# A change to a kernel

A Trainium2 kernel in raw Bass. Each change is traced through the code before it is run; then its result is given, and at the end why.

## The inputs

From the reference program:

~~~python
kernel_name = 'mk_xattn_ffn_d1_seqx_r4_c6ec25'
~~~

The reference program's inputs, by name, type and shape:

~~~text
x: float32 [16, 128, 256]
ctx_1024: float32 [16, 128, 256]
L0_xattn_wqg: float32 [256]
L0_xattn_bqg: float32 [256]
L0_xattn_wkg: float32 [256]
L0_xattn_bkg: float32 [256]
L0_xattn_wvg: float32 [256]
L0_xattn_bvg: float32 [256]
L0_xattn_wql: float32 [256]
L0_xattn_bql: float32 [256]
L0_xattn_wkl: float32 [256]
L0_xattn_bkl: float32 [256]
L0_xattn_wvl: float32 [256]
L0_xattn_bvl: float32 [256]
L0_xattn_wp: float32 [256]
L0_xattn_bp: float32 [256]
L0_ffn_gate_w: float32 [256, 8]
L0_ffn_w1: float32 [8, 256, 1024]
L0_ffn_b1: float32 [8, 1024]
L0_ffn_w2: float32 [8, 1024, 256]
L0_ffn_b2: float32 [8, 256]
~~~

## The kernel

This version passes the check below. Parts that the changes do not touch are left out, as marked.

~~~python
from contextlib import ExitStack
import concourse.bass as bass
from concourse import mybir
ALU = mybir.AluOpType
ACT = mybir.ActivationFunctionType
AX = mybir.AxisListType
F32 = mybir.dt.float32
I32 = mybir.dt.int32
BF16 = mybir.dt.bfloat16
F16 = mybir.dt.float16
P = 128
EPS = 1e-5
BIG = 3.0e38
PARAMS = 20
def after(eng, sem, value):
    if value > 0:
        eng.wait_ge(sem, value)
def xattn_moe_kernel(nc, x, ctx_in, ctx_t, qk_rows, vcol, bias9, gate, w1, b1x, w2, out):
    T, _, D = x.shape
    E = w1.shape[0]
    C = D // P
    F = w1.shape[2] // C
    FC = F // P
    NH = 4
    HD = D // NH
    TOKENS = T * P
    NB = 2 * TOKENS // P + E - 1
    ROWS = TOKENS + P
    SCALE = float(D) ** -0.5
    XSCALE = 256.0
    WSCALE = 2.0 ** 14
    NV = 4
    xn_dram = nc.dram_tensor("xn_rows", (ROWS, D + E), F32, kind="Internal").ap()
    with ExitStack() as ctx:
        def sb(name, shape, dt=F32):
            return ctx.enter_context(nc.sbuf_tensor(name, shape, dt))
        def sem(name):
            return ctx.enter_context(nc.semaphore(name))
        PIECE = 1024
        HALF = 2 * PIECE
        SLOT = 4 * PIECE
        SPARE = E
        W = sb("W", [P, E + 1, SLOT])
# ... lines 44 to 51 left out
        wscale = sb("wscale", [P, 2, E])
        y_unscale = sb("y_unscale", [P, E])
        y_scale = sb("y_scale", [P, E])
        B1, HUN, HSC, PICK = 0, FC, FC + 1, FC + 2
        EXPP = sb("EXPP", [P, E, PARAMS])
        slot_par = sb("slot_par", [P, E + 1, PARAMS])
        XP = sb("XP", [P, 3, PARAMS])
        XR = sb("XR", [P, 2 * HALF])
        X = XR[:, 0:T * D].rearrange("p (t d) -> p t d", t=T)
        XS = XR[:, :].rearrange("p (n x) -> p n x", n=2)
        XW = [XS[:, n, :].bitcast(F16).rearrange("p (c r f) -> p c r f", c=C, r=2) for n in range(2)]
        def carver(whole):
            used = [0]
            def piece(*shape):
                n = 1
                for s in shape:
                    n *= s
                a = whole[:, used[0]:used[0] + n]
                used[0] += n
                names = "abcd"[:len(shape)]
                return a.rearrange(f"p ({' '.join(names)}) -> p {' '.join(names)}", **dict(zip(names, shape)))
            return piece
# ... lines 74 to 77 left out
        CX = early(NV, D)
# ... lines 79 to 81 left out
        shared = sb("shared", [P, 7648])
        att = carver(shared)
        KW = att(2, D)
        KB = att(2, D)
# ... lines 86 to 88 left out
        pr = att(2, 4, HD)
        aT = att(C, P)
        vT = att(NV, NH, P)
        rows = shared[0:1, 2 * 2 * D:2 * 2 * D + 8 * D]
        rout = carver(shared)
        mask = rout(2, T * E)
        mk = [mask[:, n, :].rearrange("p (t e) -> p t e", e=E) for n in range(2)]
# ... lines 96 to 105 left out
        gt, gtc, eqr, eqm = [pairs[:, n, :].rearrange("p (a b) -> p a b", b=E) for n in range(4)]
        crossed = rout(NB, E - 1)
        XG = rout(3, D + E)
        XT = rout(2 * C * P)[:, :].bitcast(F16).rearrange("p (n r c t) -> p n r c t", n=2, r=2, c=C)
# ... lines 110 to 112 left out
        Y = rout(2, D)
        iotaBX = shared[:, 6400:6400 + NB * T].bitcast(F16).rearrange("p (b t) -> p b t", b=NB)
        scale_row = shared[0:1, 7024:7024 + P]
        late = carver(XR)
        ohB = late(NB * T)[:, :].bitcast(F16).rearrange("p (b t) -> p b t", b=NB)
        ohR = late(T * P)[:, :].bitcast(F16).rearrange("p (t s) -> p t s", s=P)
        ident = sb("ident", [P, P])
        ones = sb("ones", [P, P], BF16)
        ones32 = sb("ones32", [P, P])
        notri = sb("notri", [P, P], BF16)
        ones3 = sb("ones3", [3, P], BF16)
        B2 = sb("B2", [3, E + 1, D], BF16)
        B2s = sb("B2s", [3, E + 1, D], BF16)
        GW = sb("GW", [P, C, E])
        vcols = sb("vcols", [P, 2 * NH + C])
        half = sb("half", [P, 1])
# ... lines 129 to 140 left out
        iotaB128 = sb("iotaB128", [P, NB])
        iotaR = sb("iotaR", [P, P], F16)
        eyeE = sb("eyeE", [P, E, E])
        tokid = sb("tokid", [P, 2, T])
        slotno = sb("slotno", [P, 1])
        segm = sb("segm", [P, E, T])
        m12 = sb("m12", [P, 2, T])
# ... lines 148 to 151 left out
        slot_f = sb("slot_f", [P, 2 * T])
        blk_h = sb("blk_h", [P, 2 * T], F16)
        cnt_i = sb("cnt_i", [P, E], I32)
        cnt_blk = sb("cnt_blk", [P, E], I32)
        key = sb("key", [P, E])
        rank = sb("rank", [P, E])
        permf = sb("permf", [P, E + 1])
        perm = sb("perm", [P, E + 1], I32)
        offs = sb("offs", [P, E])
        ends = sb("ends", [P, E])
        endr = sb("endr", [P, E])
        step_e = sb("step_e", [P, E])
        slot_of = sb("slot_of", [P, NB])
        wslot = sb("wslot", [P, NB], I32)
# ... lines 166 to 170 left out
        ps = [ctx.enter_context(nc.psum_tensor(f"bank{n}", [P, 512], F32)) for n in range(8)]
        pS = [ps[n][:, 0:4 * HD].rearrange("p (c g e) -> p c g e", c=C, g=2) for n in range(2)]
        ex = [ps[n][:, 4 * HD:8 * HD].rearrange("p (a e) -> p a e", e=HD) for n in range(2)]
        QW = ps[2][:, :].rearrange("p (g d) -> p g d", g=2)
        QB = ps[3][:, :].rearrange("p (g d) -> p g d", g=2)
# ... lines 176 to 181 left out
        pGram = ps[7][:, :].rearrange("p (e f) -> p e f", f=P)
        pGram2 = [ps[n][:, 0:P] for n in range(4)]
        pSum = ps[7][:, 0:3 * E]
        pTok = ps[4][:, 0:NB]
# ... lines 186 to 190 left out
        vt_in = [sem(f"vt_in{n}") for n in range(NV)]
        rows_in, v_in, g_in, b1_in, bias_in = (sem("rows_in"), sem("v_in"), sem("g_in"), sem("b1_in"), sem("bias_in"))
        w_in = [sem(f"w_in{n}") for n in range(4)]
        bias_cut, bias_placed = sem("bias_cut"), sem("bias_placed")
        w1s_in = [sem(f"w1s_in{n}") for n in range(2)]
        par_in = [sem(f"par_in{n}") for n in range(3)]
        zero_out = sem("zero_out")
        xn_out = [sem(f"xn_out{n}") for n in range(NV)]
        x1_out = sem("x1_out")
        filled, made, eye_step = sem("filled"), sem("made"), sem("eye_step")
        spread, kc_ok, wp_ok = sem("spread"), sem("kc_ok"), sem("wp_ok")
        b1sq_ok, gram_ok, diag_ok, trace_ok = sem("b1sq_ok"), sem("gram_ok"), sem("diag_ok"), sem("trace_ok")
        gram2_ok, trace2_ok = sem("gram2_ok"), sem("trace2_ok")
        wsum_mm, scale_step, scale1_ok = sem("wsum_mm"), sem("scale_step"), sem("scale1_ok")
        wsum2_mm, scale2_step, scale2_ok = sem("wsum2_mm"), sem("scale2_step"), sem("scale2_ok")
        st1a, st1, rs1a, rs1_ok = sem("st1a"), sem("st1"), sem("rs1a"), sem("rs1_ok")
# ... lines 207 to 210 left out
        xn_ok, xt_ok, xts_ok, l_ok = sem("xn_ok"), sem("xt_ok"), sem("xts_ok"), sem("l_ok")
        route = sem("route")
        gap_ok, gate_exp, mask_ok, rank_ok = sem("gap_ok"), sem("gate_exp"), sem("mask_ok"), sem("rank_ok")
        ohb_ok, ohr_ok, table_mm, tok_ok = sem("ohb_ok"), sem("ohr_ok"), sem("table_mm"), sem("tok_ok")
        perm_ok, wslot_ok, comb_ok, comb_out = sem("perm_ok"), sem("wslot_ok"), sem("comb_ok"), sem("comb_out")
        comb_step, den_ok = sem("comb_step"), sem("den_ok")
        high_ok, low_ok, param_ok, b2_ok = sem("high_ok"), sem("low_ok"), sem("param_ok"), sem("b2_ok")
# ... lines 218 to 224 left out
        FIRST, LAST = -2, T + 4
        CONVERTED = 4 * E
        MADE = 10
        FETCH = (0, 1, 2, 4, 5, 6, 8, 9, 10, 11, 12, 13, 14, 15, 16, 17)
        PRODUCT = (3, 4, 5, 7, 8, 9, 11, 12)
        SUMS1 = 14
        def rs1_calls(t):
            return 1 if t == 0 else 2 + t // 4
        def piece(slot, n, part=None):
            at = n * PIECE
            if part is None:
                return W[:, slot, at:at + PIECE]
            return Wh[:, slot, 2 * at + part * PIECE:2 * at + (part + 1) * PIECE]
        def whole(a):
            return a.rearrange("p a x -> p (a x)")
        def params_of(b):
            return slot_par[:, SPARE, :] if b < 4 else XP[:, b % 3, :]
        def par_uses(b):
            return (b - 4) // 3 + 1
        block = ctx.enter_context(nc.Block())
        @block.sync
        def _(sp):
            def load_x(a, b, n):
                sp.dma_start(X[:, a:b, :], x[a:b].rearrange("t p d -> p t d")).then_inc(x_in[n], 16)
            def load_ctx(t):
                sp.dma_start(CX[:, t % NV, :], ctx_in[t]).then_inc(c_in[t % NV], 16)
            def load_vt(t):
                sp.dma_start(vT[:, t % NV].rearrange("p h n -> p (h n)"), ctx_t[t]).then_inc(vt_in[t % NV], 16)
# ... lines 253 to 260 left out
            load_vt(1)
            load_ctx(3)
            sp.wait_ge(bias_cut, 5)
            for r in range(3):
                sp.dma_start(B2[r:r + 1, :, :], bias_part[:, r, :]).then_inc(bias_placed, 16)
            load_vt(2)
            sp.wait_ge(filled, 5)
# ... lines 268 to 315 left out
        def _(pool):
# ... lines 317 to 332 left out
            def attention(i):
# ... lines 334 to 345 left out
                if 0 <= t < T:
                    pool.wait_ge(c_in[t % NV], 16 * (t // NV + 1))
                    if t == 0:
                        pool.wait_ge(kc_ok, 1)
                    after(pool, s_ok, t - 1)
                    c = CX[:, t % NV, :].rearrange("p (o d) -> p o d", o=1).broadcast_to([P, 2, D])
                    pool.tensor_tensor(k[:, t % 2], c, KW, ALU.mult).then_inc(kmul, 1)
                    if t == 0:
                        factors(0, 1)
                        pool.wait_ge(kc_ok, 2)
                    pool.wait_ge(kmul, t + 1)
                    pool.tensor_tensor(k[:, t % 2], k[:, t % 2], KB, ALU.add).then_inc(k_ok, 1)
                for at, a, b in ((-2, 1, 4), (1, 4, 8), (5, 8, 12), (9, 12, 16)):
# ... lines 359 to 361 left out
            def factors(a, b):
                calls[0] += 1
                inv = rs1[:, a:b]
                pool.wait_ge(st1, b)
                pool.tensor_tensor(inv, mv1[:, a:b, 1:2].rearrange("p t o -> p (t o)"),
                                   eps[:, :].broadcast_to([P, b - a]), ALU.add).then_inc(rs1a, 1)
                pool.wait_ge(rs1a, calls[0])
                pool.tensor_tensor(inv, inv, half[:, :].broadcast_to([P, b - a]), ALU.pow).then_inc(rs1_ok, 1)
# ... lines 370 to 414 left out
                                            bounds_check=ROWS - 1, oob_is_err=True).then_inc(added, 16)
        @block.scalar
        def _(act):
            act.dma_start(rows, qk_rows).then_inc(rows_in, 16)
            for n, to in enumerate((KW, KB)):
                act.wait_ge(spread, n + 1)
                act.activation(to.rearrange("p g d -> p (g d)"), ps[n][:, :], ACT.Copy).then_inc(kc_ok, 1)
            act.wait_ge(v_in, 16)
            act.activation(vcols[:, 2 * NH:], vcols[:, 2 * NH:], ACT.Copy, scale=2.0).then_inc(wp_ok, 1)
            for i in range(FIRST, LAST):
# ... lines 425 to 454 left out
            def square_sums(e):
                act.wait_ge(gram2_ok, e + 1)
                act.activation(pGram2[e % 4], pGram2[e % 4], ACT.Relu, accum_out=wsq[:, 2 * E + e:2 * E + e + 1])\
                   .then_inc(trace2_ok, 1)
            def high(n, src, dst, scales):
                act.activation(whole(piece(dst, n, 0)), whole(piece(src, n)), ACT.Copy,
                               scale=scales).then_inc(high_ok, 1)
            def params(src, dst):
                act.activation(slot_par[:, dst, :], EXPP[:, src, :], ACT.Copy).then_inc(param_ok, 1)
            def biases(src, dst):
                act.activation(B2s[:, dst, :], B2[:, src, :], ACT.Copy, scale=y_scale[0:3, src]).then_inc(b2_ok, 1)
            for e in range(2):
                square_sums(e)
            act.wait_ge(gap_ok, 1)
            act.activation(ew, sel, ACT.Exp).then_inc(gate_exp, 1)
            act.wait_ge(gate_exp, 1)
            act.activation(idle[:, :], sel[:, 0:1], ACT.Gelu).then_inc(gelu_set, 1)
            for e in range(2, 4):
                square_sums(e)
            act.wait_ge(comb_ok, 1)
            act.dma_start(xn_dram[0:TOKENS, D:D + E].rearrange("(t p) e -> p t e", p=P), comb).then_inc(comb_out, 16)
            act.wait_ge(scale1_ok, 3)
            act.wait_ge(perm_ok, 1)
            act.wait_ge(bias_placed, 16 * 3)
            for n in range(NV):
                act.wait_ge(xn_out[n], 16 * (T // NV))
            held = {"src": bass.ds(act.value_load(perm[0:1, 1:2], min_val=0, max_val=E - 1), 1)}
            spare_slot = slice(SPARE, SPARE + 1)
            for n in range(2):
                high(n, held["src"], spare_slot, wscale[:, 0, held["src"]])
            for e in range(4, E):
                square_sums(e)
            for i in range(-1, NB + 1):
                b = i + 1
                if b < NB:
                    act.wait_ge(gt_ok, b + 1)
                    after(act, h_ok, 2 * (b - 1))
                    act.activation(XT[:, b % 2, 0], pGT, ACT.Copy, scale=XSCALE).then_inc(xh_ok, 1)
                if i == -1:
                    act.wait_ge(scale2_ok, 3)
                    params(held["src"], spare_slot)
                    for n in range(2, 4):
                        high(n, held["src"], spare_slot, wscale[:, 1, held["src"]])
                    biases(held["src"], spare_slot)
                if 0 <= i < CONVERTED - 4:
                    u, g = i % 4, i // 4
                    if u == 0:
                        held["dst"] = held["src"]
                        held["src"] = bass.ds(act.value_load(perm[0:1, g + 2:g + 3], min_val=0, max_val=E - 1), 1)
                    act.wait_ge(low_ok, i + 1)
                    high(u, held["src"], held["dst"], wscale[:, u // 2, held["src"]])
                    if u == 0:
                        params(held["src"], held["dst"])
# ... lines 508 to 530 left out
        def _(dve):
            def col(a):
                return a.rearrange("p (e o) -> p e o", o=1).broadcast_to([P, E, E])
            def stats(t):
                dve.bn_stats(st6[:, 0, t % 2, :], X[:, t, :]).then_inc(st1a, 1)
            def aggregate(t):
                dve.wait_ge(st1a, t + 1)
                dve.bn_aggr(mv1[:, t, :], st6[:, 0, t % 2, :]).then_inc(st1, 1)
            def traces(r):
                dve.wait_ge(gram_ok, 4 * (r + 1))
                dve.tensor_tensor(gsq, pGram, ident[:, :].rearrange("p (o f) -> p o f", o=1).broadcast_to([P, 4, P]),
                                  ALU.mult).then_inc(diag_ok, 1)
                dve.wait_ge(diag_ok, r + 1)
                dve.tensor_reduce(wsq[:, 4 * r:4 * r + 4], gsq, AX.X, ALU.add).then_inc(trace_ok, 1)
# ... lines 545 to 549 left out
            dve.memset(ident[:, :], 0.0).then_inc(filled, 1)
            dve.memset(notri[:, :], 0.0).then_inc(filled, 1)
            dve.memset(ones[:, :], 1.0).then_inc(filled, 1)
            dve.memset(ones3[:, :], 1.0).then_inc(filled, 1)
            dve.memset(segm[:, :, 1:T], 1.0).then_inc(filled, 1)
            dve.memset(segm[:, :, 0:1], 0.0).then_inc(filled, 1)
            dve.wait_ge(x_in[0], 16)
            stats(0)
            aggregate(0)
            dve.wait_ge(bias_in, 16)
# ... lines 560 to 568 left out
            def power_of(cols, step, first):
                bits = wpow2[:, cols]
                dve.tensor_scalar(bits, wsum[:, cols].bitcast(I32), 0x7F800000, 1, ALU.bitwise_and, ALU.arith_shift_right)\
                   .then_inc(step, 1)
                dve.wait_ge(step, first + 1)
                dve.tensor_scalar(bits, bits, -1.0, float(0x5F000000), ALU.mult, ALU.add).then_inc(step, 1)
                dve.wait_ge(step, first + 2)
                dve.tensor_scalar(bits, bits, 0x7F800000, None, ALU.bitwise_and).then_inc(step, 1)
                dve.wait_ge(step, first + 3)
                dve.tensor_scalar(winv[:, cols], bits, -1.0, float(0x7F000000), ALU.mult, ALU.add).then_inc(step, 1)
            up, down = wpow2[:, :].bitcast(F32), winv[:, :].bitcast(F32)
            def scales_of_first():
                dve.wait_ge(wsum_mm, 1)
                dve.tensor_scalar(wsum[:, 0:2 * E], pSum[:, 0:2 * E], 1e-30, None, ALU.max).then_inc(scale_step, 1)
                dve.wait_ge(scale_step, 1)
                dve.scalar_tensor_tensor(out=wsum[:, E:2 * E], in0=wsum[:, 0:E], scalar=float(D), in1=wsum[:, E:2 * E],
                                         op0=ALU.mult, op1=ALU.add).then_inc(scale_step, 1)
                dve.wait_ge(scale_step, 2)
                power_of(slice(0, 2 * E), scale_step, 2)
                dve.tensor_scalar(wscale[:, 0, :], up[:, 0:E], WSCALE, None, ALU.mult).then_inc(scale1_ok, 1)
                dve.tensor_scalar(EXPP[:, :, HSC], up[:, E:2 * E], WSCALE, None, ALU.mult).then_inc(scale1_ok, 1)
                dve.wait_ge(scale_step, 6)
                dve.tensor_scalar(EXPP[:, :, HUN], down[:, 0:E], 1.0 / (WSCALE * XSCALE), None, ALU.mult)\
                   .then_inc(scale1_ok, 1)
            def scales_of_second():
                dve.wait_ge(wsum2_mm, 1)
                dve.tensor_scalar(wsum[:, 2 * E:], pSum[:, 2 * E:], 1e-30, None, ALU.max).then_inc(scale2_step, 1)
                dve.wait_ge(scale2_step, 1)
                power_of(slice(2 * E, 3 * E), scale2_step, 1)
                dve.tensor_scalar(wscale[:, 1, :], up[:, 2 * E:], WSCALE, None, ALU.mult).then_inc(scale2_ok, 1)
                dve.scalar_tensor_tensor(out=y_scale[:, :], in0=up[:, 2 * E:], scalar=WSCALE * WSCALE,
                                         in1=up[:, E:2 * E], op0=ALU.mult, op1=ALU.mult).then_inc(scale2_ok, 1)
                dve.wait_ge(scale2_step, 5)
                dve.scalar_tensor_tensor(out=y_unscale[:, :], in0=down[:, 2 * E:], scalar=1.0 / (WSCALE * WSCALE),
                                         in1=down[:, E:2 * E], op0=ALU.mult, op1=ALU.mult).then_inc(scale2_step, 1)
                dve.wait_ge(scale2_step, 6)
                dve.tensor_tensor(EXPP[:, :, PICK:PICK + E], eyeE[:, :, :], col(y_unscale[:, :]), ALU.mult)\
                   .then_inc(scale2_ok, 1)
# ... lines 607 to 611 left out
            for i in range(FIRST, LAST):
# ... lines 613 to 617 left out
                                      negate=True).then_inc(max_ok, 1)
                tq, ts = i + 2, i + 6
                if tq < T:
                    dve.wait_ge(rs1_ok, rs1_calls(tq))
                    dve.wait_ge(spread, 4)
                    after(dve, q_ok, tq)
                    dve.scalar_tensor_tensor(out=qu, in0=X[:, tq:tq + 1, :].broadcast_to([P, 2, D]),
                                             scalar=mv1[:, tq, 0:1], in1=QW,
# ... lines 626 to 630 left out
                if tq < T:
                    after(dve, s_ok, tq - 1)
                    dve.wait_ge(qmul, tq + 1)
                    dve.scalar_tensor_tensor(out=q[:, tq % 2], in0=qu, scalar=rs1[:, tq:tq + 1],
                                             in1=QB, op0=ALU.mult, op1=ALU.add).then_inc(q_ok, 1)
                if ts < T:
                    aggregate(ts)
                if i - 1 in PRODUCT and PRODUCT.index(i - 1) % 4 == 3:
                    traces(PRODUCT.index(i - 1) // 4)
                if i == T:
                    scales_of_first()
                if i == 3:
                    dve.wait_ge(b1_in, 16)
# ... lines 644 to 671 left out
            def chain(ins):
                ins.then_inc(route, 1)
                steps[0] += 1
                dve.wait_ge(route, steps[0])
            def beside(ins):
                ins.then_inc(route, 1)
                steps[0] += 1
            def over_e(a):
                return a.rearrange("p (t o) -> p t o", o=1).broadcast_to([P, T, E])
            def row(a):
                return a.rearrange("p (o e) -> p o e", o=1).broadcast_to([P, E, E])
# ... lines 683 to 733 left out
            dve.wait_ge(x1_out, 16 * T)
            for n in range(NV):
                dve.wait_ge(xn_out[n], 16 * (T // NV))
            dve.tensor_tensor(ohB, iotaBX, blk_h[:, :].rearrange("p (o t) -> p o t", o=1).broadcast_to([P, NB, N2]),
                              ALU.is_equal).then_inc(ohb_ok, 1)
            for t in range(N2):
                dve.tensor_scalar(ohR[:, t, :], iotaR[:, :], slot_f[:, t:t + 1], tokens[:, t:t + 1],
                                  ALU.is_equal, ALU.mult).then_inc(ohr_ok, 1)
            dve.wait_ge(table_mm, N2)
            chain(dve.tensor_scalar(tv[:, :], pTok, 0.0, slotno[:, 0:1], ALU.is_ge, ALU.mult))
            dve.scalar_tensor_tensor(out=row_of[:, :], in0=pTok, scalar=float(TOKENS), in1=tv[:, :],
                                     op0=ALU.add, op1=ALU.add).then_inc(tok_ok, 1)
            def low(n, src, dst, scales):
                dve.scalar_tensor_tensor(out=whole(piece(dst, n, 1)), in0=whole(piece(src, n)), scalar=scales,
                                         in1=whole(piece(dst, n, 0)), op0=ALU.mult, op1=ALU.subtract).then_inc(low_ok, 1)
            held = {"src": bass.ds(dve.value_load(perm[0:1, 1:2], min_val=0, max_val=E - 1), 1)}
            spare_slot = slice(SPARE, SPARE + 1)
            for n in range(2):
                dve.wait_ge(high_ok, n + 1)
                low(n, held["src"], spare_slot, wscale[:, 0, held["src"]])
            def by_rank(a):
                return a.rearrange("p (o j) -> p o j", o=1).broadcast_to([P, NB, E - 1])
            chain(dve.tensor_tensor(ends[:, :], offs[:, :], cnt_blk[:, :], ALU.add))
            beside(dve.tensor_tensor(eqm, eqr, row(ends[:, :]), ALU.mult))
            chain(dve.tensor_tensor(step_e[:, 0:E - 1], permf[:, 1:E], permf[:, 0:E - 1], ALU.subtract))
            chain(dve.tensor_reduce(endr[:, :], eqm, AX.X, ALU.add))
            chain(dve.tensor_tensor(crossed, iotaB128[:, :].rearrange("p (b o) -> p b o", o=1).broadcast_to([P, NB, E - 1]),
                                    by_rank(endr[:, 0:E - 1]), ALU.is_ge))
            chain(dve.tensor_tensor(crossed, crossed, by_rank(step_e[:, 0:E - 1]), ALU.mult))
            chain(dve.tensor_reduce(slot_of[:, :], crossed, AX.X, ALU.add))
            dve.tensor_scalar(wslot[:, :], slot_of[:, :], float(SPARE), None, ALU.add).then_inc(wslot_ok, 1)
            for i in range(-1, NB + 1):
                b = i + 1
                if b < NB:
                    dve.wait_ge(xh_ok, b + 1)
                    after(dve, h_ok, 2 * (b - 1))
                    dve.scalar_tensor_tensor(out=XT[:, b % 2, 1], in0=pGT, scalar=XSCALE, in1=XT[:, b % 2, 0],
                                             op0=ALU.mult, op1=ALU.subtract).then_inc(gts_ok, 1)
                if i == -1:
                    scales_of_second()
                    for n in range(2, 4):
                        dve.wait_ge(high_ok, n + 1)
                        low(n, held["src"], spare_slot, wscale[:, 1, held["src"]])
                b = i
                converting = 0 <= i < CONVERTED - 4
                if converting and i % 4 == 0:
                    held["dst"] = held["src"]
                    held["src"] = bass.ds(dve.value_load(perm[0:1, i // 4 + 2:i // 4 + 3], min_val=0, max_val=E - 1), 1)
                if 0 <= b < NB:
                    n, par = b % 2, params_of(b)
                    if b >= 4:
                        dve.wait_ge(par_in[b % 3], 16 * par_uses(b))
                    for m in range(2):
# ... lines 787 to 798 left out
                            dve.tensor_tensor(picks[:, n, :], XG[:, b % 3, D:D + E], par[:, PICK:PICK + E], ALU.mult)\
                               .then_inc(pick_ok, 1)
                        if m == 0 and converting:
                            dve.wait_ge(high_ok, i + 5)
                            low(i % 4, held["src"], held["dst"], wscale[:, (i % 4) // 2, held["src"]])
                    dve.wait_ge(pick_ok, b + 1)
                    dve.tensor_reduce(w_of[:, b:b + 1], picks[:, n, :], AX.X, ALU.add).then_inc(got_w, 1)
                    for m in range(2):
# ... lines 807 to 812 left out
        def _(pe):
            def squares(to, w):
                pe.wait_ge(w_in[w % 4], 16 * (w // 4 + 1))
                for j in range(2 * PIECE // P):
                    at = (w // E) * HALF + j * P
                    cols = Wtop[:, w % E, at:at + P, 1:2].rearrange("p x o -> p (x o)")
                    mm = pe.matmul(to, cols, cols, start=(j == 0), stop=(j == 2 * PIECE // P - 1))
                return mm
            def squares_of_second(e):
                after(pe, trace2_ok, e - 3)
                squares(pGram2[e % 4], E + e).then_inc(gram2_ok, 1)
            pe.wait_ge(filled, 2)
            pe.wait_ge(rows_in, 16)
            for n, (by, first) in enumerate(((ones32[0:1, :], 4), (ones32[0:1, :], 6), (scale_row, 0),
                                             (scale_row, 2))):
                pe.matmul(ps[n][:, :], by, rows[:, first * D:(first + 2) * D], start=True, stop=True).then_inc(spread, 1)
            pe.wait_ge(made, 1)
            for i in range(FIRST, LAST):
                t = i + 1
                if 0 <= t < T:
                    n = t % 2
# ... lines 834 to 863 left out
                    w = PRODUCT.index(i)
                    after(pe, trace_ok, w // 4)
                    squares(pGram[:, w % 4, :], w).then_inc(gram_ok, 1)
                if i == SUMS1:
                    pe.wait_ge(trace_ok, 2)
                    pe.wait_ge(b1sq_ok, 2)
                    pe.matmul(pSum[:, 0:2 * E], ones32[:, :], wsq[:, 0:2 * E], start=True, stop=True).then_inc(wsum_mm, 1)
# ... lines 871 to 890 left out
            by_expert = chosen[:, :].rearrange("p (t e) -> p e t", e=E)
            pe.matmul(pBack, notri[:, :], by_expert, start=True, stop=True)
            pe.matmul(pCount, ones[:, :], by_expert, start=True, stop=True).then_inc(rank_ok, 1)
            for e in range(2, 5):
                squares_of_second(e)
            pe.wait_ge(ohb_ok, 1)
            for t in range(2 * T):
                pe.wait_ge(ohr_ok, t + 1)
                pe.matmul(pTok, ohR[:, t, :], ohB[:, :, t], start=(t == 0), stop=(t == 2 * T - 1)).then_inc(table_mm, 1)
            for e in range(5, E):
                squares_of_second(e)
            pe.wait_ge(trace2_ok, E)
            pe.matmul(pSum[:, 2 * E:], ones32[:, :], wsq[:, 2 * E:], start=True, stop=True).then_inc(wsum2_mm, 1)
            for i in range(-1, NB + 1):
                b = i + 1
                if b < NB:
                    pe.wait_ge(xg_ok[b % 3], 16 * (b // 3 + 1))
# ... lines 908 to 952 left out
def kernel(**inputs):
# ... lines 954 to 959 left out
    T, N, D = x.shape
    att = {s: _np.asarray(inputs[f"L0_xattn_{s}"]) for s in
           ("wqg", "bqg", "wkg", "bkg", "wvg", "bvg", "wql", "bql", "wkl", "bkl", "wvl", "bvl", "wp", "bp")}
    w1, w2 = _np.asarray(inputs["L0_ffn_w1"]), _np.asarray(inputs["L0_ffn_w2"])
    b1, b2, gate = (_np.asarray(inputs[f"L0_ffn_{s}"]) for s in ("b1", "b2", "gate_w"))
    E, _, F = w1.shape
    def by_head(a, b):
        return _np.concatenate([a.reshape(4, D // 4).T, b.reshape(4, D // 4).T], axis=0)
    per_head = ctx.reshape(T, N, 4, D // 4).transpose(0, 3, 2, 1)
    b1x = _np.zeros((N, E, 20), b1.dtype)
    b1x[:, :, 0:F // N] = b1.reshape(E, F // N, N).transpose(2, 0, 1)
    laid = {
        "x": x,
        "ctx": ctx,
        "ctx_t": _np.concatenate([per_head, per_head], axis=1).reshape(T, N, 4 * N),
        "qk_rows": _np.concatenate([att[s] for s in ("wqg", "wql", "bqg", "bql", "wkg", "wkl", "bkg", "bkl")])[None, :],
        "vcol": _np.concatenate([by_head(att["wvg"], att["wvl"]), by_head(att["bvg"], att["bvl"]),
                                 att["wp"].reshape(D // N, N).T], axis=1),
        "bias9": _np.concatenate([b2, att["bp"][None, :]], axis=0),
# ... lines 979 to 985 left out
    for name, a in laid.items():
        a = _np.ascontiguousarray(a)
        arrays[f"in_{name}"] = a
        args.append(nc.dram_tensor(f"in_{name}", a.shape, _mybir.dt.from_np(a.dtype), kind="ExternalInput").ap())
    args.append(nc.dram_tensor("out_0", (T * N + N, D), _mybir.dt.float32, kind="ExternalOutput").ap())
# ... lines 991 to 994 left out
~~~

## The check

Each version is built for the chip and then run in the instruction-level simulator with its race detector on. The run must end, and the outputs must be finite and agree with the reference within bounds. A version can fail by a data race, a semaphore race, a deadlock, NaN or inf, wrong values, a read of memory that it has not written, or a refusal by the build. The simulator fills memory that was never written with NaN and refuses most reads of bytes that still belong to an earlier tile.

## Change 1, to the kernel above

~~~diff
--- before.py
+++ after.py
@@ -15,7 +15,7 @@
 def after(eng, sem, value):
     if value > 0:
         eng.wait_ge(sem, value)
-def xattn_moe_kernel(nc, x, ctx_in, ctx_t, qk_rows, vcol, bias9, gate, w1, b1x, w2, out):
+def xattn_moe_kernel(nc, x, ctx_in, ctx_t, q_rows, ck, vcol, bias9, gate, w1, b1x, w2, out):
     T, _, D = x.shape
     E = w1.shape[0]
     C = D // P
@@ -89,7 +89,7 @@
         pr = att(2, 4, HD)
         aT = att(C, P)
         vT = att(NV, NH, P)
-        rows = shared[0:1, 2 * 2 * D:2 * 2 * D + 8 * D]
+        rows = shared[0:1, 2 * 2 * D:2 * 2 * D + 4 * D]
         rout = carver(shared)
         mask = rout(2, T * E)
         mk = [mask[:, n, :].rearrange("p (t e) -> p t e", e=E) for n in range(2)]
@@ -115,14 +115,15 @@
         scale_row = shared[0:1, 7024:7024 + P]
         late = carver(XR)
         ohB = late(NB * T)[:, :].bitcast(F16).rearrange("p (b t) -> p b t", b=NB)
+        V = late(NB * T)[:, :].bitcast(F16).rearrange("p (b t) -> p b t", b=NB)
         ohR = late(T * P)[:, :].bitcast(F16).rearrange("p (t s) -> p t s", s=P)
         ident = sb("ident", [P, P])
         ones = sb("ones", [P, P], BF16)
         ones32 = sb("ones32", [P, P])
         notri = sb("notri", [P, P], BF16)
-        ones3 = sb("ones3", [3, P], BF16)
-        B2 = sb("B2", [3, E + 1, D], BF16)
-        B2s = sb("B2s", [3, E + 1, D], BF16)
+        ones3 = sb("ones3", [P, P], BF16)
+        B2 = sb("B2", [P, E + 1, D], BF16)
+        B2s = sb("B2s", [P, E + 1, D], BF16)
         GW = sb("GW", [P, C, E])
         vcols = sb("vcols", [P, 2 * NH + C])
         half = sb("half", [P, 1])
@@ -141,7 +142,7 @@
         iotaB128 = sb("iotaB128", [P, NB])
         iotaR = sb("iotaR", [P, P], F16)
         eyeE = sb("eyeE", [P, E, E])
-        tokid = sb("tokid", [P, 2, T])
+        tokid = sb("tokid", [P, 2, T], F16)
         slotno = sb("slotno", [P, 1])
         segm = sb("segm", [P, E, T])
         m12 = sb("m12", [P, 2, T])
@@ -191,14 +192,15 @@
         vt_in = [sem(f"vt_in{n}") for n in range(NV)]
         rows_in, v_in, g_in, b1_in, bias_in = (sem("rows_in"), sem("v_in"), sem("g_in"), sem("b1_in"), sem("bias_in"))
         w_in = [sem(f"w_in{n}") for n in range(4)]
-        bias_cut, bias_placed = sem("bias_cut"), sem("bias_placed")
+        bias_cut, bias_placed, bias_zero = sem("bias_cut"), sem("bias_placed"), sem("bias_zero")
         w1s_in = [sem(f"w1s_in{n}") for n in range(2)]
         par_in = [sem(f"par_in{n}") for n in range(3)]
         zero_out = sem("zero_out")
         xn_out = [sem(f"xn_out{n}") for n in range(NV)]
         x1_out = sem("x1_out")
         filled, made, eye_step = sem("filled"), sem("made"), sem("eye_step")
-        spread, kc_ok, wp_ok = sem("spread"), sem("kc_ok"), sem("wp_ok")
+        spread, wp_ok = sem("spread"), sem("wp_ok")
+        kw_in, kb_in = sem("kw_in"), sem("kb_in")
         b1sq_ok, gram_ok, diag_ok, trace_ok = sem("b1sq_ok"), sem("gram_ok"), sem("diag_ok"), sem("trace_ok")
         gram2_ok, trace2_ok = sem("gram2_ok"), sem("trace2_ok")
         wsum_mm, scale_step, scale1_ok = sem("wsum_mm"), sem("scale_step"), sem("scale1_ok")
@@ -211,7 +213,7 @@
         xn_ok, xt_ok, xts_ok, l_ok = sem("xn_ok"), sem("xt_ok"), sem("xts_ok"), sem("l_ok")
         route = sem("route")
         gap_ok, gate_exp, mask_ok, rank_ok = sem("gap_ok"), sem("gate_exp"), sem("mask_ok"), sem("rank_ok")
-        ohb_ok, ohr_ok, table_mm, tok_ok = sem("ohb_ok"), sem("ohr_ok"), sem("table_mm"), sem("tok_ok")
+        v_ok, ohr_ok, table_mm, tok_ok = sem("v_ok"), sem("ohr_ok"), sem("table_mm"), sem("tok_ok")
         perm_ok, wslot_ok, comb_ok, comb_out = sem("perm_ok"), sem("wslot_ok"), sem("comb_ok"), sem("comb_out")
         comb_step, den_ok = sem("comb_step"), sem("den_ok")
         high_ok, low_ok, param_ok, b2_ok = sem("high_ok"), sem("low_ok"), sem("param_ok"), sem("b2_ok")
@@ -225,7 +227,7 @@
         FIRST, LAST = -2, T + 4
         CONVERTED = 4 * E
         MADE = 10
-        FETCH = (0, 1, 2, 4, 5, 6, 8, 9, 10, 11, 12, 13, 14, 15, 16, 17)
+        FETCH = (0, 1, 2, 4, 5, 6, 8, 9, 10, 12, 13, 14, 15, 16, 17, 18)
         PRODUCT = (3, 4, 5, 7, 8, 9, 11, 12)
         SUMS1 = 14
         def rs1_calls(t):
@@ -261,6 +263,7 @@
             load_vt(1)
             load_ctx(3)
             sp.wait_ge(bias_cut, 5)
+            sp.wait_ge(bias_zero, 3)
             for r in range(3):
                 sp.dma_start(B2[r:r + 1, :, :], bias_part[:, r, :]).then_inc(bias_placed, 16)
             load_vt(2)
@@ -346,13 +349,13 @@
                 if 0 <= t < T:
                     pool.wait_ge(c_in[t % NV], 16 * (t // NV + 1))
                     if t == 0:
-                        pool.wait_ge(kc_ok, 1)
+                        factors(0, 1)
+                        pool.wait_ge(kw_in, 16)
                     after(pool, s_ok, t - 1)
                     c = CX[:, t % NV, :].rearrange("p (o d) -> p o d", o=1).broadcast_to([P, 2, D])
                     pool.tensor_tensor(k[:, t % 2], c, KW, ALU.mult).then_inc(kmul, 1)
                     if t == 0:
-                        factors(0, 1)
-                        pool.wait_ge(kc_ok, 2)
+                        pool.wait_ge(kb_in, 16)
                     pool.wait_ge(kmul, t + 1)
                     pool.tensor_tensor(k[:, t % 2], k[:, t % 2], KB, ALU.add).then_inc(k_ok, 1)
                 for at, a, b in ((-2, 1, 4), (1, 4, 8), (5, 8, 12), (9, 12, 16)):
@@ -415,10 +418,9 @@
                                             bounds_check=ROWS - 1, oob_is_err=True).then_inc(added, 16)
         @block.scalar
         def _(act):
-            act.dma_start(rows, qk_rows).then_inc(rows_in, 16)
-            for n, to in enumerate((KW, KB)):
-                act.wait_ge(spread, n + 1)
-                act.activation(to.rearrange("p g d -> p (g d)"), ps[n][:, :], ACT.Copy).then_inc(kc_ok, 1)
+            act.dma_start(rows, q_rows).then_inc(rows_in, 16)
+            act.dma_start(KW.rearrange("p g d -> p (g d)"), ck[:, 0:2 * D]).then_inc(kw_in, 16)
+            act.dma_start(KB.rearrange("p g d -> p (g d)"), ck[:, 2 * D:4 * D]).then_inc(kb_in, 16)
             act.wait_ge(v_in, 16)
             act.activation(vcols[:, 2 * NH:], vcols[:, 2 * NH:], ACT.Copy, scale=2.0).then_inc(wp_ok, 1)
             for i in range(FIRST, LAST):
@@ -462,46 +464,46 @@
             def params(src, dst):
                 act.activation(slot_par[:, dst, :], EXPP[:, src, :], ACT.Copy).then_inc(param_ok, 1)
             def biases(src, dst):
-                act.activation(B2s[:, dst, :], B2[:, src, :], ACT.Copy, scale=y_scale[0:3, src]).then_inc(b2_ok, 1)
+                act.activation(B2s[0:3, dst, :], B2[0:3, src, :], ACT.Copy, scale=y_scale[0:3, src]).then_inc(b2_ok, 1)
             for e in range(2):
                 square_sums(e)
             act.wait_ge(gap_ok, 1)
             act.activation(ew, sel, ACT.Exp).then_inc(gate_exp, 1)
             act.wait_ge(gate_exp, 1)
             act.activation(idle[:, :], sel[:, 0:1], ACT.Gelu).then_inc(gelu_set, 1)
-            for e in range(2, 4):
+            for e in range(2, 5):
                 square_sums(e)
             act.wait_ge(comb_ok, 1)
             act.dma_start(xn_dram[0:TOKENS, D:D + E].rearrange("(t p) e -> p t e", p=P), comb).then_inc(comb_out, 16)
             act.wait_ge(scale1_ok, 3)
             act.wait_ge(perm_ok, 1)
             act.wait_ge(bias_placed, 16 * 3)
+            act.wait_ge(bias_zero, 3)
             for n in range(NV):
                 act.wait_ge(xn_out[n], 16 * (T // NV))
             held = {"src": bass.ds(act.value_load(perm[0:1, 1:2], min_val=0, max_val=E - 1), 1)}
             spare_slot = slice(SPARE, SPARE + 1)
             for n in range(2):
                 high(n, held["src"], spare_slot, wscale[:, 0, held["src"]])
-            for e in range(4, E):
+            for e in range(5, E):
                 square_sums(e)
+            act.wait_ge(scale2_ok, 3)
+            params(held["src"], spare_slot)
+            for n in range(2, 4):
+                high(n, held["src"], spare_slot, wscale[:, 1, held["src"]])
+            biases(held["src"], spare_slot)
             for i in range(-1, NB + 1):
                 b = i + 1
                 if b < NB:
                     act.wait_ge(gt_ok, b + 1)
                     after(act, h_ok, 2 * (b - 1))
                     act.activation(XT[:, b % 2, 0], pGT, ACT.Copy, scale=XSCALE).then_inc(xh_ok, 1)
-                if i == -1:
-                    act.wait_ge(scale2_ok, 3)
-                    params(held["src"], spare_slot)
-                    for n in range(2, 4):
-                        high(n, held["src"], spare_slot, wscale[:, 1, held["src"]])
-                    biases(held["src"], spare_slot)
-                if 0 <= i < CONVERTED - 4:
-                    u, g = i % 4, i // 4
+                if 1 <= i < CONVERTED - 3:
+                    u, g = (i - 1) % 4, (i - 1) // 4
                     if u == 0:
                         held["dst"] = held["src"]
                         held["src"] = bass.ds(act.value_load(perm[0:1, g + 2:g + 3], min_val=0, max_val=E - 1), 1)
-                    act.wait_ge(low_ok, i + 1)
+                    act.wait_ge(low_ok, i)
                     high(u, held["src"], held["dst"], wscale[:, u // 2, held["src"]])
                     if u == 0:
                         params(held["src"], held["dst"])
@@ -550,9 +552,13 @@
             dve.memset(ident[:, :], 0.0).then_inc(filled, 1)
             dve.memset(notri[:, :], 0.0).then_inc(filled, 1)
             dve.memset(ones[:, :], 1.0).then_inc(filled, 1)
-            dve.memset(ones3[:, :], 1.0).then_inc(filled, 1)
+            dve.memset(ones3[:, :], 0.0).then_inc(bias_zero, 1)
             dve.memset(segm[:, :, 1:T], 1.0).then_inc(filled, 1)
             dve.memset(segm[:, :, 0:1], 0.0).then_inc(filled, 1)
+            dve.wait_ge(bias_zero, 1)
+            dve.memset(ones3[0:3, :], 1.0).then_inc(filled, 1)
+            dve.memset(B2[:, :, :], 0.0).then_inc(bias_zero, 1)
+            dve.memset(B2s[:, :, :], 0.0).then_inc(bias_zero, 1)
             dve.wait_ge(x_in[0], 16)
             stats(0)
             aggregate(0)
@@ -618,8 +624,7 @@
                                       negate=True).then_inc(max_ok, 1)
                 tq, ts = i + 2, i + 6
                 if tq < T:
-                    dve.wait_ge(rs1_ok, rs1_calls(tq))
-                    dve.wait_ge(spread, 4)
+                    dve.wait_ge(spread, 1)
                     after(dve, q_ok, tq)
                     dve.scalar_tensor_tensor(out=qu, in0=X[:, tq:tq + 1, :].broadcast_to([P, 2, D]),
                                              scalar=mv1[:, tq, 0:1], in1=QW,
@@ -631,13 +636,15 @@
                 if tq < T:
                     after(dve, s_ok, tq - 1)
                     dve.wait_ge(qmul, tq + 1)
+                    dve.wait_ge(rs1_ok, rs1_calls(tq))
+                    dve.wait_ge(spread, 2)
                     dve.scalar_tensor_tensor(out=q[:, tq % 2], in0=qu, scalar=rs1[:, tq:tq + 1],
                                              in1=QB, op0=ALU.mult, op1=ALU.add).then_inc(q_ok, 1)
                 if ts < T:
                     aggregate(ts)
                 if i - 1 in PRODUCT and PRODUCT.index(i - 1) % 4 == 3:
                     traces(PRODUCT.index(i - 1) // 4)
-                if i == T:
+                if i == SUMS1 + 1:
                     scales_of_first()
                 if i == 3:
                     dve.wait_ge(b1_in, 16)
@@ -734,11 +741,12 @@
             dve.wait_ge(x1_out, 16 * T)
             for n in range(NV):
                 dve.wait_ge(xn_out[n], 16 * (T // NV))
-            dve.tensor_tensor(ohB, iotaBX, blk_h[:, :].rearrange("p (o t) -> p o t", o=1).broadcast_to([P, NB, N2]),
-                              ALU.is_equal).then_inc(ohb_ok, 1)
+            chain(dve.tensor_tensor(ohB, iotaBX, blk_h[:, :].rearrange("p (o t) -> p o t", o=1)
+                                    .broadcast_to([P, NB, N2]), ALU.is_equal))
+            dve.tensor_tensor(V, ohB, tokens.rearrange("p (o t) -> p o t", o=1).broadcast_to([P, NB, N2]),
+                              ALU.mult).then_inc(v_ok, 1)
             for t in range(N2):
-                dve.tensor_scalar(ohR[:, t, :], iotaR[:, :], slot_f[:, t:t + 1], tokens[:, t:t + 1],
-                                  ALU.is_equal, ALU.mult).then_inc(ohr_ok, 1)
+                dve.tensor_scalar(ohR[:, t, :], iotaR[:, :], slot_f[:, t:t + 1], None, ALU.is_equal).then_inc(ohr_ok, 1)
             dve.wait_ge(table_mm, N2)
             chain(dve.tensor_scalar(tv[:, :], pTok, 0.0, slotno[:, 0:1], ALU.is_ge, ALU.mult))
             dve.scalar_tensor_tensor(out=row_of[:, :], in0=pTok, scalar=float(TOKENS), in1=tv[:, :],
@@ -746,22 +754,24 @@
             def low(n, src, dst, scales):
                 dve.scalar_tensor_tensor(out=whole(piece(dst, n, 1)), in0=whole(piece(src, n)), scalar=scales,
                                          in1=whole(piece(dst, n, 0)), op0=ALU.mult, op1=ALU.subtract).then_inc(low_ok, 1)
+            scales_of_second()
             held = {"src": bass.ds(dve.value_load(perm[0:1, 1:2], min_val=0, max_val=E - 1), 1)}
             spare_slot = slice(SPARE, SPARE + 1)
             for n in range(2):
                 dve.wait_ge(high_ok, n + 1)
                 low(n, held["src"], spare_slot, wscale[:, 0, held["src"]])
-            def by_rank(a):
-                return a.rearrange("p (o j) -> p o j", o=1).broadcast_to([P, NB, E - 1])
-            chain(dve.tensor_tensor(ends[:, :], offs[:, :], cnt_blk[:, :], ALU.add))
-            beside(dve.tensor_tensor(eqm, eqr, row(ends[:, :]), ALU.mult))
-            chain(dve.tensor_tensor(step_e[:, 0:E - 1], permf[:, 1:E], permf[:, 0:E - 1], ALU.subtract))
-            chain(dve.tensor_reduce(endr[:, :], eqm, AX.X, ALU.add))
-            chain(dve.tensor_tensor(crossed, iotaB128[:, :].rearrange("p (b o) -> p b o", o=1).broadcast_to([P, NB, E - 1]),
-                                    by_rank(endr[:, 0:E - 1]), ALU.is_ge))
-            chain(dve.tensor_tensor(crossed, crossed, by_rank(step_e[:, 0:E - 1]), ALU.mult))
-            chain(dve.tensor_reduce(slot_of[:, :], crossed, AX.X, ALU.add))
-            dve.tensor_scalar(wslot[:, :], slot_of[:, :], float(SPARE), None, ALU.add).then_inc(wslot_ok, 1)
+            def slots_of_blocks():
+                def by_rank(a):
+                    return a.rearrange("p (o j) -> p o j", o=1).broadcast_to([P, NB, E - 1])
+                chain(dve.tensor_tensor(ends[:, :], offs[:, :], cnt_blk[:, :], ALU.add))
+                beside(dve.tensor_tensor(eqm, eqr, row(ends[:, :]), ALU.mult))
+                chain(dve.tensor_tensor(step_e[:, 0:E - 1], permf[:, 1:E], permf[:, 0:E - 1], ALU.subtract))
+                chain(dve.tensor_reduce(endr[:, :], eqm, AX.X, ALU.add))
+                chain(dve.tensor_tensor(crossed, iotaB128[:, :].rearrange("p (b o) -> p b o", o=1).broadcast_to([P, NB, E - 1]),
+                                        by_rank(endr[:, 0:E - 1]), ALU.is_ge))
+                chain(dve.tensor_tensor(crossed, crossed, by_rank(step_e[:, 0:E - 1]), ALU.mult))
+                chain(dve.tensor_reduce(slot_of[:, :], crossed, AX.X, ALU.add))
+                dve.tensor_scalar(wslot[:, :], slot_of[:, :], float(SPARE), None, ALU.add).then_inc(wslot_ok, 1)
             for i in range(-1, NB + 1):
                 b = i + 1
                 if b < NB:
@@ -770,15 +780,15 @@
                     dve.scalar_tensor_tensor(out=XT[:, b % 2, 1], in0=pGT, scalar=XSCALE, in1=XT[:, b % 2, 0],
                                              op0=ALU.mult, op1=ALU.subtract).then_inc(gts_ok, 1)
                 if i == -1:
-                    scales_of_second()
                     for n in range(2, 4):
                         dve.wait_ge(high_ok, n + 1)
                         low(n, held["src"], spare_slot, wscale[:, 1, held["src"]])
                 b = i
-                converting = 0 <= i < CONVERTED - 4
-                if converting and i % 4 == 0:
+                converting = 1 <= i < CONVERTED - 3
+                u, g = (i - 1) % 4, (i - 1) // 4
+                if converting and u == 0:
                     held["dst"] = held["src"]
-                    held["src"] = bass.ds(dve.value_load(perm[0:1, i // 4 + 2:i // 4 + 3], min_val=0, max_val=E - 1), 1)
+                    held["src"] = bass.ds(dve.value_load(perm[0:1, g + 2:g + 3], min_val=0, max_val=E - 1), 1)
                 if 0 <= b < NB:
                     n, par = b % 2, params_of(b)
                     if b >= 4:
@@ -799,8 +809,10 @@
                             dve.tensor_tensor(picks[:, n, :], XG[:, b % 3, D:D + E], par[:, PICK:PICK + E], ALU.mult)\
                                .then_inc(pick_ok, 1)
                         if m == 0 and converting:
-                            dve.wait_ge(high_ok, i + 5)
-                            low(i % 4, held["src"], held["dst"], wscale[:, (i % 4) // 2, held["src"]])
+                            dve.wait_ge(high_ok, i + 4)
+                            low(u, held["src"], held["dst"], wscale[:, u // 2, held["src"]])
+                        if m == 0 and i == 0:
+                            slots_of_blocks()
                     dve.wait_ge(pick_ok, b + 1)
                     dve.tensor_reduce(w_of[:, b:b + 1], picks[:, n, :], AX.X, ALU.add).then_inc(got_w, 1)
                     for m in range(2):
@@ -818,15 +830,20 @@
                     cols = Wtop[:, w % E, at:at + P, 1:2].rearrange("p x o -> p (x o)")
                     mm = pe.matmul(to, cols, cols, start=(j == 0), stop=(j == 2 * PIECE // P - 1))
                 return mm
+            def keep_busy(to, n):
+                for _ in range(n):
+                    pe.matmul(to, ones[:, :], ones[:, :], start=True, stop=True)
             def squares_of_second(e):
                 after(pe, trace2_ok, e - 3)
                 squares(pGram2[e % 4], E + e).then_inc(gram2_ok, 1)
             pe.wait_ge(filled, 2)
             pe.wait_ge(rows_in, 16)
-            for n, (by, first) in enumerate(((ones32[0:1, :], 4), (ones32[0:1, :], 6), (scale_row, 0),
-                                             (scale_row, 2))):
-                pe.matmul(ps[n][:, :], by, rows[:, first * D:(first + 2) * D], start=True, stop=True).then_inc(spread, 1)
+            for n in range(2):
+                pe.matmul(ps[2 + n][:, :], scale_row, rows[:, 2 * n * D:(2 * n + 2) * D], start=True, stop=True)\
+                  .then_inc(spread, 1)
             pe.wait_ge(made, 1)
+            pe.wait_ge(filled, 8)
+            keep_busy(pGram[:, 3, :], 28)
             for i in range(FIRST, LAST):
                 t = i + 1
                 if 0 <= t < T:
@@ -864,6 +881,12 @@
                     w = PRODUCT.index(i)
                     after(pe, trace_ok, w // 4)
                     squares(pGram[:, w % 4, :], w).then_inc(gram_ok, 1)
+                elif 0 <= i < T + 2 and i != SUMS1:
+                    done = sum(1 for p in PRODUCT if p < i)
+                    after(pe, trace_ok, done // 4)
+                    if i > SUMS1:
+                        pe.wait_ge(scale_step, 1)
+                    keep_busy(pGram[:, 3, :], 12)
                 if i == SUMS1:
                     pe.wait_ge(trace_ok, 2)
                     pe.wait_ge(b1sq_ok, 2)
@@ -891,16 +914,15 @@
             by_expert = chosen[:, :].rearrange("p (t e) -> p e t", e=E)
             pe.matmul(pBack, notri[:, :], by_expert, start=True, stop=True)
             pe.matmul(pCount, ones[:, :], by_expert, start=True, stop=True).then_inc(rank_ok, 1)
-            for e in range(2, 5):
-                squares_of_second(e)
-            pe.wait_ge(ohb_ok, 1)
-            for t in range(2 * T):
-                pe.wait_ge(ohr_ok, t + 1)
-                pe.matmul(pTok, ohR[:, t, :], ohB[:, :, t], start=(t == 0), stop=(t == 2 * T - 1)).then_inc(table_mm, 1)
-            for e in range(5, E):
+            for e in range(2, E):
                 squares_of_second(e)
             pe.wait_ge(trace2_ok, E)
             pe.matmul(pSum[:, 2 * E:], ones32[:, :], wsq[:, 2 * E:], start=True, stop=True).then_inc(wsum2_mm, 1)
+            pe.wait_ge(v_ok, 1)
+            for t in range(2 * T):
+                pe.wait_ge(ohr_ok, t + 1)
+                pe.matmul(pTok, ohR[:, t, :], V[:, :, t], start=(t == 0), stop=(t == 2 * T - 1)).then_inc(table_mm, 1)
+            keep_busy(pGram2[0], 32)
             for i in range(-1, NB + 1):
                 b = i + 1
                 if b < NB:
@@ -972,7 +994,8 @@
         "x": x,
         "ctx": ctx,
         "ctx_t": _np.concatenate([per_head, per_head], axis=1).reshape(T, N, 4 * N),
-        "qk_rows": _np.concatenate([att[s] for s in ("wqg", "wql", "bqg", "bql", "wkg", "wkl", "bkg", "bkl")])[None, :],
+        "q_rows": _np.concatenate([att[s] for s in ("wqg", "wql", "bqg", "bql")])[None, :],
+        "ck": _np.tile(_np.concatenate([att[s] for s in ("wkg", "wkl", "bkg", "bkl")])[None, :], (N, 1)),
         "vcol": _np.concatenate([by_head(att["wvg"], att["wvl"]), by_head(att["bvg"], att["bvl"]),
                                  att["wp"].reshape(D // N, N).T], axis=1),
         "bias9": _np.concatenate([b2, att["bp"][None, :]], axis=0),
~~~

### Trace

1. Hunks, in diff order.
- Signature and host: `qk_rows` becomes `q_rows` and `ck` (the k rows tiled to 128 rows); `rows` shrinks from 8D to 4D columns.
- `late` carve: `V` added between `ohB` and `ohR`. `ones3`, `B2`, `B2s` go from 3 to P partitions. `tokid` becomes F16.
- Semaphores: `bias_zero`, `kw_in`, `kb_in`, `v_ok` added; `kc_ok`, `ohb_ok` removed. `FETCH` skips 11 and ends at 18.
- SP waits `bias_zero` 3. Pool runs `factors(0, 1)` first and waits `kw_in`, `kb_in`.
- ACT: two DMAs replace the K copies; squares split at 5; spare-slot work precedes the block loop; conversion runs one block later.
- DVE: new memsets; `spread`/`rs1_ok` waits moved; `scales_of_first` at i=15; `V`; `scales_of_second` earlier; `slots_of_blocks` at block 0; conversion shifted.
- PE: two spread matmuls; `keep_busy` into bank 7 columns 384..511 and bank 0 columns 0..127; second squares before the token table.

2. Host order. `laid` gives x, ctx, ctx_t, q_rows, ck, vcol, bias9, as the signature does. `ck[:, 0:2 * D]` is wkg,wkl and the rest bkg,bkl. `rows` holds wqg,wql,bqg,bql; matmul n=0 fills bank 2 (`QW`) and n=1 bank 3 (`QB`). Closed.

3. Does `rows` overlap something written too early? With D=256, KW and KB end at 1024 and `rows` is 1024..2048 on partition 0. `pr` (512), `aT` (256) and `vT` (2048) must end by 6400, where `iotaBX` begins, which leaves 2560 columns: q (1024), k (1024), qu (512). The old code let Pool write k[:,0] after the first spread matmul alone, while the second read 2560..3072 and the others 1024..2048. Of the possible orders only q, k, qu puts k[:,0] clear of these, at 2048..2560. So q is on `rows`, and its write has `dve.wait_ge(spread, 2)`; k and qu lie above it. The layout lines are left out, but the inference agrees with every printed bound.

4. `qu` lost its `rs1_ok` wait. Does it read `mv1[:, tq, 0:1]` before bn_aggr has landed? The Trainium skill's VectorE page says a same-engine read of a statistic can be stale without a semaphore or an intervening op. For tq=4, `aggregate(4)` is in iteration -2 and the read in iteration 2; between them lie several q and qu ops, with waits such as `qmul` tq+1 on DVE ops issued later than the bn_aggr. For tq=0 the bias section and its wait stand between. VectorE's queue is strict FIFO, so a wait on a later DVE op covers the earlier bn_aggr too. The q write that needs `rs1` still has its `rs1_ok` wait, and `QB` its spread 2. No stale read is seen; where the aggregates of 1..3 sit is left out.

5. Memsets. `ones3` zeroed gives `bias_zero` 1, DVE waits for it, then rows 0..2 become 1.0. B2 and B2s bring it to 3. None waits on another engine, so SP's wait ends. B2 rows are then placed by DMA, and ACT waits `bias_placed` and `bias_zero` before `B2s[0:3]`. A PE read of all 128 rows of B2s follows `b2_ok`, which follows `bias_zero` 3. Rows 3..127 are zero in both operands, so the sum is unchanged. `filled`: the six printed increments and those for ones32 and scale_row give at least 8, which `pe.wait_ge(filled, 8)` needs; the latter lines are left out, but the wait for 2 before those two tiles fits.

6. `keep_busy` in bank 7. i=0,1,2,6: no wait, and column group 3 is rewritten by w=3 at i=7 with start. i=10: done=6, so `trace_ok` 1. i=13: done=8, `trace_ok` 2. i=15..17: `scale_step` 1, so DVE's read of `pSum` is over. Does start=True spoil anything? The PSUM page says it clears bits, not data; groups w=4,5 are complete, so their sums remain.

7. Cycle from those waits? PE at i=13 waits on DVE iteration 13's traces, exactly the distance of the old PE i=8 on DVE i=8. DVE i=15 waits on PE i=14's `wsum_mm`, as traces at DVE i=8 wait on PE i=7. PE i=15 then waits on DVE i=15. The distances agree and the code position is the same.

8. Second squares. PE runs e=2..7, waiting `trace2_ok` up to 4, then waits for 8. ACT runs e=2,3,4, then waits `comb_ok`, `scale1_ok`, `perm_ok`, then runs 5..7. The DVE results that these need come before its `table_mm` wait, so the table follows with no cycle. W pieces 8..15 arrive under FETCH up to 18, inside LAST=20. Banks: e=5,6,7 use 1,2,3, now ahead of DVE's table work; `pBack` and `pCount` cannot share 2, 3 or 0, because e=2..4 already followed them unguarded. Their bank is left out. Bank 0 in `keep_busy(pGram2[0], 32)` is past `trace2_ok` E, so ACT's e=4 is over.

9. `V`. The carve is 624+624+2048=3296 of 4096 columns. The writes follow `x1_out` and `xn_out`, as `ohR` did, and both halves of XR were already overlapped by the old table, so a later reload must already follow it. `chain` orders ohB before V, `v_ok` V before PE. Token numbers: `row_of` adds TOKENS=2048 to pTok, and an empty slot gives 0, so stored ids are -2048..-1, exact in F16; each sum has one nonzero term. How `tokid` is generated is left out; `iotaR` is already F16.

10. Spare slot. DVE: tok_ok, `scales_of_second` (needs `wsum2_mm`, which PE issues before the table), then high_ok 1,2. ACT: high 0,1, squares, `scale2_ok` 3, params, high 2,3, then the loop. Neither waits on a later step of the other. `pSum` is now read earlier than before, so a later bank 7 write is no nearer.

11. Conversion. j=i-1 runs 0..27 for i=1..28. ACT waits `low_ok` i (j+1), DVE `high_ok` i+4 (j+5): the old counts. `perm` indices g+2 run 2..8. Is the last piece now too late? Rank 1 has j=0..3, so W1 pieces are done in iterations 1,2 and W2 pieces in 3,4. Block 4 may be of rank 1, and piece 3's low is in DVE iteration 4 after m=0's work. If the fetch of block 4's W1 waited for all eight lows, DVE would wait for h of block 4 and h for that low: a deadlock. If it waits for W1's two pieces (`low_ok` 6, iteration 2), and the second layer for 8, there is none. The deciding SP and PE lines are left out; XW holds only W1 (C*2*F halves = 2048 words), so a split wait is natural.

12. `slots_of_blocks` at block 0: `params_of(b)` uses the spare slot for b<4, so `wslot` is first needed for block 4. Its `rout` buffers are separately carved. A wait on `wslot_ok` ahead of block 0 is not printed.

13. No printed line fails. The riskiest access is block 4's weights against the one-block-later low; what closes it for W1 is iteration 2's low of piece 1, provided the unseen waits count pieces. The forecast is a pass, with deadlock the main alternative.

Verdict before the run: it passes the check (chance of passing: 68 in 100).

### Result

The version passed the check. It also gave the right result on a Trainium2 chip.

## Why change 1 passed

A near version failed with a data race:

~~~text
PsumBankConflict: PSUM bank conflict (core 0): DVE READ(bank7) and the earlier PE WRITE(bank7) both use PSUM bank 7, partitions 0-31, and nothing orders them: the earlier instruction is PE instruction #526 and engine DVE is only synchronized with PE instructions through #514.
Prior Instruction I-6510 :  PE Matmult out=[dt.float32@bank7_set+384:[[512, 128], [1, 128]]] in=[dt.bfloat16@ones_set:[[128, 128], [1, 128]], dt.bfloat16@ones_set:[[128, 128], [1, 128]]] start_tensor_calc=True stop_tensor_calc=True tile_size=(128, 128) tile_position=(0, 0) 
[cut]
~~~

From that version to this one:

~~~diff
--- before.py
+++ after.py
@@ -645,5 +645,5 @@
                 if i - 1 in PRODUCT and PRODUCT.index(i - 1) % 4 == 3:
                     traces(PRODUCT.index(i - 1) // 4)
-                if i == T:
+                if i == SUMS1 + 1:
                     scales_of_first()
                 if i == 3:
@@ -885,4 +885,6 @@
                     done = sum(1 for p in PRODUCT if p < i)
                     after(pe, trace_ok, done // 4)
+                    if i > SUMS1:
+                        pe.wait_ge(scale_step, 1)
                     keep_busy(pGram[:, 3, :], 12)
                 if i == SUMS1:
~~~

The near version broke at the new filler in bank 7. `keep_busy(pGram[:, 3, :], 12)` also runs at i=15, 16 and 17, just after PE's i=14 matmul into `pSum`, which is `ps[7]`. DVE reads that result in `scales_of_first`, after `dve.wait_ge(wsum_mm, 1)`. That wait orders the read behind the sum only, not against later fillers.

The passing version has `if i > SUMS1: pe.wait_ge(scale_step, 1)`. The first `scale_step` increment sits on the `tensor_scalar` that reads `pSum[:, 0:2 * E]`, so the filler starts after the read. Moving the call to `i == SUMS1 + 1` puts that increment in DVE's i=15, the iteration PE's i=15 waits on. The wait with the call left at `i == T` is not run.

The near version lacks both. Its message names PE #526, a matmul of `ones` into `bank7_set+384`, against a DVE read of bank 7, with DVE synchronized only through #514. The message as printed gives no DVE operand; likely it is that `pSum` read, since fillers after the `traces` reads wait on `trace_ok`.

Disjoint columns do not help. The message decides by bank and partitions, and the Trainium skill's PSUM page says any two engines on one bank and quadrant at the same time collide. The near version on a chip: not run.

The trace in hindsight. Steps 6 and 7 decided it: step 6 closed the bank 7 pair with "`scale_step` 1, so DVE's read of `pSum` is over", and step 7 checked that PE i=15 waits on DVE i=15. Step 13 ranked block 4's late low as riskiest, whereas the near version broke at the pair of step 6.

Steps 3, 4, 5, 8, 9, 11 and 12 rested partly on left-out lines: the q, k, qu layout, the place of the aggregates of 1..3, two `filled` increments, the bank of `pBack` and `pCount`, `tokid`'s values, the waits on `low_ok`, and the first use of `wslot`. The pass shows that none of these breaks the check here; it does not show what those lines say. Step 8 left bank 1, used by e=5, unexcluded.

To carry over. When filler matmuls are added to a PSUM bank that another engine still reads, make each filler wait for an increment carried by that read itself or by a later compute instruction of the reading engine, even if the columns are disjoint, and check that the read is issued early enough for the wait to end.
